# A change to a kernel

A Trainium2 kernel in raw Bass. Each change is traced through the code before it is run; then its result is given, and at the end why.

## The inputs

From the reference program:

~~~python
kernel_name = 'mk_xattn_ffn_d2_seqx_r8_27bf2f'
~~~

The reference program's inputs, by name, type and shape:

~~~text
x: float32 [4, 256, 128]
ctx_1024: float32 [4, 256, 128]
L0_xattn_Wq: float32 [128, 128]
L0_xattn_bq: float32 [128]
L0_xattn_Wk: float32 [128, 128]
L0_xattn_bk: float32 [128]
L0_xattn_Wv: float32 [128, 128]
L0_xattn_bv: float32 [128]
L0_xattn_Wo: float32 [128, 128]
L0_xattn_bo: float32 [128]
L0_ffn_gate_w1: float32 [128, 128]
L0_ffn_gate_b1: float32 [128]
L0_ffn_gate_w2: float32 [8, 128]
L0_ffn_gate_b2: float32 [8]
L0_ffn_W1: float32 [512, 128]
L0_ffn_b1: float32 [512]
L0_ffn_W2: float32 [128, 512]
L0_ffn_b2: float32 [128]
L0_ffn_TW1: float32 [8, 512, 128]
L0_ffn_Tb1: float32 [8, 512]
L0_ffn_TW2: float32 [8, 128, 512]
L0_ffn_Tb2: float32 [8, 128]
L1_xattn_wq_w: float32 [128, 1024]
L1_xattn_wq_b: float32 [1024]
L1_xattn_wk_w: float32 [128, 1024]
L1_xattn_wk_b: float32 [1024]
L1_xattn_wv_w: float32 [128, 1024]
L1_xattn_wv_b: float32 [1024]
L1_xattn_mk: float32 [1, 128, 1024]
L1_xattn_mv: float32 [1, 128, 1024]
L1_xattn_wo_w: float32 [1024, 128]
L1_xattn_wo_b: float32 [128]
L1_ffn_Wr: float32 [128, 8]
L1_ffn_router_bias: float32 [8]
L1_ffn_Wg: float32 [4, 128, 64]
L1_ffn_Wu: float32 [4, 128, 64]
L1_ffn_Wd: float32 [4, 64, 128]
L1_ffn_conv_w: float32 [4, 1, 128]
L1_ffn_conv_b: float32 [128]
~~~

## The kernel

This version passes the check below. Parts that the changes do not touch are left out, as marked.

~~~python
from contextlib import ExitStack
import numpy as np
import concourse.bass as bass
from concourse import mybir
F32 = mybir.dt.float32
BF16 = mybir.dt.bfloat16
ALU = mybir.AluOpType
ACT = mybir.ActivationFunctionType
AX = mybir.AxisListType
P = 128
B, S, D = 4, 256, 128
T = B * S
NT = T // P
TB = S // P
H = 16
DK0 = D // H
DK1 = 64
MEM = 128
KT1 = (S + MEM) // P
E, F = 8, 512
J = P // E
FC = F // P
EM, EI = 4, 64
KC = 4
EPS = 1e-5
BF16_ONES = float(np.array(0x3F803F80, np.uint32).view(np.float32))
CUBIC = 0.044715
SETS = 4
ROWS0 = P // SETS
PACK = {}
def _pack(name, *widths):
    at = 0
    for key, w in widths:
        PACK[key] = (name, at, w)
        at += w
    return at
N_EARLY = _pack("early", ("wk0", D), ("wv0", D), ("wq0", D), ("ident", P), ("bk0", 1), ("bq0", 1),
                ("gb1", 1), ("gb2", 1), ("b1", FC), ("bq1", H // 2), ("bk1", H // 2), ("convw", KC))
N_LATE = _pack("late", ("wo0", D), ("pick", 2 * 32), ("gw1", D), ("gw2", P),
               ("delta", J), ("w1", F), ("w2", FC * D), ("tb1", F), ("tb2", D), ("wgu", 2 * EM * EI),
               ("wd", 2 * D), ("wr", E), ("before", E * E))
ROWS = {}
_at = 0
for _k, _w in (("bv0", D), ("bo0", D), ("b2", D), ("bo1", D), ("convb", D), ("rb", E), ("bv1", H * DK1)):
# ... lines 45 to 50 stand in the diff
    def small(kind, key, readers, banks):
        units.append((kind, key, (banks[ring[0] % len(banks)],), readers))
        ring[0] += 1
    def double(kind, key, readers, banks):
        ring[0] += ring[0] % 2
        at = ring[0] % len(banks)
        units.append((kind, key, banks[at:at + 2], readers))
        ring[0] += 2
    def two(kind, key, readers, banks):
        at = ring[0] % len(banks)
        units.append((kind, key, (banks[at], banks[(at + 1) % len(banks)]), readers))
        ring[0] += 2
    def step(kind, key, engines="v"):
        units.append((kind, key, (), engines))
    def place(todo, banks):
        for kind, key, readers in todo:
            if readers in ("", "A"):
                step(kind, key, "a" if readers else "v")
            elif kind == "a1":
                double(kind, key, readers, banks)
            else:
                small(kind, key, readers, banks)
    everything, wide, narrow0, narrow1 = tuple(range(8)), (0, 1, 2, 3, 4, 5), (4, 5, 6, 7), (0, 1, 7)
# ... lines 74 to 91 left out
    def scores(b, g):
        for u in (2 * g, 2 * g + 1):
            at = 2 * (u % 2)
# ... lines 95 to 118 left out
        for key in due[:-1]:
            two("a0", key, "v", narrow0)
        scores(b, g)
        for key in due[-1:]:
# ... lines 123 to 188 left out
    pairs = H // 2
    for c in range(pairs):
        for qt in range(TB):
            double("a1", (0, c, qt), "v", wide)
        place(beside[c], wide)
        if c + 2 < pairs:
            small("q1", (0, c + 2), "a", wide)
    step("parts1", (0,))
    for c in range(3):
        small("q1", (1, c), "a", wide)
    small("t1", (0,), "v", wide)
# ... lines 200 to 224 stand in the diff
        spare = narrow1 if b == B - 1 else narrow1[2:]
        if nb < B:
            double("a1", (nb, nc_, 0), "v", narrow1[:2])
        units.append(("s1", (b, hp), (2, 3, 4, 5), "a"))
        if nb < B:
            double("a1", (nb, nc_, 1), "v", narrow1[:2])
        if hp == pairs - 1 and b + 1 < B:
            step("parts1", (b + 1,))
        if n:
            after(n - 1)
# ... lines 235 to 255 stand in the diff
        place([(kind, (B - 1,), readers)] if kind == "pass" else
              [(kind, (t,), readers) for t in range(NT - TB, NT)], everything)
    return units
def xattn_ffn_kernel(nc, x, ctx_t, early, late, rows, tw1, tw2, wq1, wk1, wv1, wo1, mem_k, mem_v, out):
    units = schedule()
    index, count, read_count, when_read = {}, {}, {}, {}
    last_of_bank, before = {}, []
    for kind, key, banks, readers in units:
        count[kind] = count.get(kind, 0) + 1
        index[kind, key] = (count[kind], banks)
        before.append([last_of_bank.get(k) for k in banks])
        reads = len(banks) if kind == "a0" else 1
        for who in readers or "v":
            read_count[kind, who] = read_count.get((kind, who), 0) + reads
# ... lines 270 to 273 left out
    with ExitStack() as ctx:
        def sb(name, shape, dt=F32):
            return ctx.enter_context(nc.sbuf_tensor(name, shape, dt))
        sems = {}
        def sem(name):
            if name not in sems:
                sems[name] = ctx.enter_context(nc.semaphore(name))
            return sems[name]
        psum = ctx.enter_context(nc.psum_tensor("psum", [P, 8, 512], F32))
        scores1 = psum[:, 2:6, :].rearrange("p (j b) n -> p j (b n)", j=2)[:, :, 0:KT1 * S]
        r_q = sb("r_q", [P, 2 * H * S])
# ... lines 285 to 287 left out
        r_w = sb("r_w", [P, 6144])
        r_v = sb("r_v", [P, NT * H * DK1])
        tw_sb = [r_q[:, i * 4096:(i + 1) * 4096] for i in (1, 0)]
        pairs, keys = H // 2, S + MEM
# ... lines 292 to 300 left out
        wq1_sb, wk1_sb, wv1_sb, wo1_sb = (r_w[:, i * 1024:(i + 1) * 1024] for i in range(4))
        pick_max = r_w[:, 4096:4096 + pairs * P // 2].bitcast(BF16).rearrange("p (c m) -> p c m", c=pairs)
# ... lines 303 to 305 left out
        ct1 = [r_o[:, i * 2048:(i + 1) * 2048].rearrange("p (c s) -> p c s", c=H // 2) for i in range(2)]
        ff_u = [r_o[:, b * 1024:(b + 1) * 1024] for b in range(B)]
        ff_y = [r_q[:, 4096 + b * 1024:4096 + (b + 1) * 1024] for b in range(B)]
        sums1 = r_k[:, 6144:8192]
        out_and_sums = r_ko[:, 6144:12288].rearrange("p (n c s) -> p n c s", n=3, s=S)
        inverse1 = r_q[:, 4096:6144].rearrange("p (c s) -> p c s", s=S)
# ... lines 312 to 318 stand in the diff
            "p (t i j) -> p t i j", t=TB, i=E) for i in range(2))
        ctx_sb = sb("ctx_sb", [P, T])
        early_sb = sb("early_sb", [P, N_EARLY])
        late_sb = sb("late_sb", [P, N_LATE])
        rows_sb = sb("rows_sb", [P, N_ROWS])
        def pk(key, p=P):
            name, at, w = PACK[key]
            return (early_sb if name == "early" else late_sb)[0:p, at:at + w]
        xs = [sb("x0_sb", [P, NT, D]), sb("x1_sb", [P, NT, D]), sb("x2_sb", [P, NT, D])]
        xs.append(xs[0])
        xb = xs
        xn = sb("xn", [P, NT, D])
        xt = sb("xt", [P, T])
        stats = sb("stats", [P, NT, 6])
# ... lines 333 to 337 left out
        nm0 = sb("nm0", [P, 3, TB, P])
        bias0 = sb("bias0", [P, SETS, 2])
        ident_bf = sb("ident_bf", [P, P], BF16)
        nm_part1 = sb("nm_part1", [P, TB, 2, DK1], BF16)
        nmt1 = sb("nmt1", [P, 2, S], BF16)
        pick_sum = sb("pick_sum", [P, 2, pairs])
        rden1 = sb("rden1", [P, 2, S])
        rden0 = rden1[:, 0, :]
        ones64 = sb("ones64", [P, DK1])
        hsum = sb("hsum", [P, B])
        gate_relu = rden1[:, 1, :]
        gcol = sb("gcol", [P, B])
        gwide = sb("gwide", [P, B, P])
        gdiag = sb("gdiag", [P, B, J])
# ... lines 352 to 358 stand in the diff
        inverse_rows = nc.dram_tensor("inverse_rows", [2, 2048], F32).ap()
        def row(key):
# ... lines 361 to 369 stand in the diff
            n, banks = index[kind, key]
            eng.wait_ge(sem(kind + "_filled"), n)
            return banks[0]
        def bank(n, cols=slice(0, 512), parts_=slice(0, P)):
            return psum[parts_, n, cols]
# ... lines 375 to 378 left out
        def _(sp):
            sp.dma_start(xs[0][:, 0:TB, :], x_tiles[:, 0:TB, :]).then_inc(sem("x_first_loaded"), 16)
            sp.dma_start(early_sb[:, :], early).then_inc(sem("early_loaded"), 16)
            sp.dma_start(ctx_sb[:, 0:S], ctx_t[:, 0:S]).then_inc(sem("ctx_first_loaded"), 16)
            sp.wait_ge(sem("bias0_cleared"), 1)
            at = PACK["bk0"][1]
            biases = early[:, at:at + 2].rearrange("(g j d) n -> j d g n", j=SETS, d=DK0)
            at = PACK["ident"][1]
            for j in range(SETS):
                rows_ = ROWS0 * j
                sp.dma_start(bias0[rows_:rows_ + DK0, :, :], biases[j]).then_inc(sem("bias0_loaded"), 16)
                sp.dma_start(bias0[rows_ + DK0:rows_ + DK0 + SETS, :, :].rearrange("p g n -> p (g n)"),
                             early[0:2 * SETS:2, at:at + 2 * SETS]).then_inc(sem("bias0_loaded"), 16)
            sp.dma_start(xs[0][:, TB:NT, :], x_tiles[:, TB:NT, :]).then_inc(sem("x_loaded"), 16)
            sp.dma_start(ctx_sb[:, S:T], ctx_t[:, S:T]).then_inc(sem("ctx_loaded"), 16)
            sp.dma_start(rows_sb[:, :], rows.broadcast_to([P, N_ROWS])).then_inc(sem("rows_loaded"), 16)
            sp.dma_start(late_sb[:, :], late).then_inc(sem("late_loaded"), 16)
            sp.dma_start(wv1_sb, wv1).then_inc(sem("wv1_loaded"), 16)
            half = tw_sb[0].shape[1] // 2
            for i, w in enumerate((tw1, tw2)):
                for j in range(2):
                    sp.dma_start(tw_sb[i][:, j * half:(j + 1) * half], w[:, j * half:(j + 1) * half]).then_inc(
                        sem("tw_loaded"), 16)
                if i == 0:
                    sp.dma_start(wk1_sb, wk1).then_inc(sem("wk1_loaded"), 16)
            sp.dma_start(wq1_sb, wq1).then_inc(sem("wq1_loaded"), 16)
            sp.dma_start(wo1_sb, wo1).then_inc(sem("wo1_loaded"), 16)
            for i in range(2):
                sp.wait_ge(sem("s0_filled"), (B - 1 + i) * 8)
                for j in range(2):
                    sp.dma_start(kb[i][j * DK1:(j + 1) * DK1, :, S:keys], mem_k[:, j::2, :]).then_inc(
# ... lines 410 to 430 stand in the diff
                sp.dma_start(out_tiles[:, t, :], xs[1][:, t, :]).then_inc(sem("out_stored"), 16)
            sp.wait_ge(sem("out_stored"), 16 * NT)
        @block.tensor
        def _(pe):
            def matmul(o, w, m, start=True, stop=True):
                return nc.tensor.matmul(o, w, m, start=start, stop=stop, skip_group_check=True)
# ... lines 437 to 446 left out
            def v0_(o, half):
                for t in range(4):
                    at = half * 512 + t * P
                    mm = matmul(bank(o, slice(t * P, (t + 1) * P)), ctx_sb[:, at:at + P], pk("wv0"))
                return mm
            def transposes(layer, o, b):
                pe.wait_ge(sem("xn_ready"), layer * B + b + 1)
# ... lines 454 to 465 left out
            def row_group(u, j):
                at = ROWS0 * (2 * (u % 2) + j)
                return u // 2, slice(at, at + ROWS0)
            def a0(o, b, u):
                for kind in ("q0", "k0"):
                    who = "v" if kind == "q0" and b == 0 else "a"
                    pe.wait_ge(sem(f"{kind}_read_{who}"), when_read[kind, (b, u // 4), who])
# ... lines 473 to 534 left out
            def merge(i, o, k):
# ... lines 536 to 538 left out
                for n in range(8):
                    at = (k * 8 + n) * P if i == 0 else (n * FC + k) * P
# ... lines 541 to 576 left out
            def a1(o, b, c, qt):
                for kind in ("qk",) if b >= 2 else ("q1", "k1"):
                    pe.wait_ge(sem(f"{kind}_read_a"), when_read[kind, (b, c), "a"])
# ... lines 580 to 592 left out
            def s1(o, b, c):
# ... lines 594 to 597 left out
                for j in range(2):
                    matmul(bank(o + 2 * j).rearrange("p (k s) -> p k s", k=2), pick_max[rows_[j], c, :],
                           nmt1[rows_[j], b % 2, :].unsqueeze(1).to_broadcast([DK1, 2, S]), stop=False)
# ... lines 601 to 606 left out
                                    qa[b % 2][rows_[j], c, :], start=False)
                return mm
            def o1(o, b, hp):
                pe.wait_ge(sem("s1_read_a"), pairs * b + hp + 1)
# ... lines 611 to 617 stand in the diff
                        w = v1[:, b * TB + kt] if kt < TB else mem_v_sb
                        matmul(bank(o, out_at, slice(j * DK1, (j + 1) * DK1)), w[:, h * DK1:(h + 1) * DK1],
                               p1[:, (H * b + h) % 4, kt, :], start=(kt == 0), stop=(kt == KT1 - 1))
                pe.wait_ge(sem("key_sum_ready"), pairs * b + hp + 1)
                for j in range(2):
                    mm = matmul(bank(o, sum_at, slice(j * DK1, (j + 1) * DK1)), ones64[:, :],
                                key_sum[:, hp % 2, j, :])
                return mm
# ... lines 626 to 648 stand in the diff
                    mm = nc.tensor.transpose(bank(o, slice(c * P, (c + 1) * P)), hid[t % 2][:, c * P:(c + 1) * P],
                                             ident)
                return mm
# ... lines 652 to 660 stand in the diff
                                pk("wd")[:, c * D:(c + 1) * D], start=False, stop=(c == 1))
                return mm
            emit = {
                "k0": k0, "v0": v0_, "q0": q0, "a0": a0, "t0": t0, "s0": s0, "o0": o0, "d0": d0, "w0": w0,
                "v1": v1_, "k1": k1, "g1": g1, "gc": gc, "mb": mb, "u1": u1, "y1": y1, "q1": q1, "qk": qk, "a1": a1, "t1": t1,
                "s1": s1, "o1": o1, "w1": w1, "rt": rt, "gu": gu, "ht": ht, "f3": f3,
# ... lines 667 to 670 left out
            for (kind, key, banks, _), earlier in zip(units, before):
# ... lines 672 to 678 left out
        def _(act):
            def done(ins, kind):
                return ins.then_inc(sem(kind + "_read_a"), 1)
            act.wait_ge(sem("early_loaded"), 16)
            act.wait_ge(sem("pads_cleared"), 1)
            def spread(to, of):
                nc.scalar.activation(to.rearrange("p g (j r) -> p g j r", j=SETS)[:, :, :, 0:DK0],
                                     of.rearrange("p (g j d) -> p g j d", g=SETS, j=SETS), ACT.Copy).then_inc(
# ... lines 687 to 689 left out
            for kind, key, banks, readers in units:
# ... lines 691 to 693 left out
                if kind in ("k0", "q0"):
                    b, i = key
                    to, bias = (k0_sb, bias0[:, :, 0]) if kind == "k0" else (q0_sb, bias0[:, :, 1])
                    if b == 0:
                        act.wait_ge(sem("bias0_loaded"), 2 * SETS * 16)
                    for j in range(2):
                        g = 2 * i + j
                        ins = nc.scalar.activation(to[:, b, g, :], bank(o, slice(j * S, (j + 1) * S)), ACT.Identity,
                                                   bias=bias[:, g:g + 1])
                    done(ins, kind)
                elif kind in ("xt0", "xt1", "xt2", "xt3"):
                    layer, b = int(kind[2]), key[0]
                    if layer == 1:
                        act.wait_ge(sem("q0_filled"), 2 * (b + 1))
                    if layer == 2:
                        act.wait_ge(sem("u1_filled"), 2 * (b + 1))
# ... lines 710 to 716 stand in the diff
                    if n >= 4:
                        act.wait_ge(sem("o0_filled"), (n - 4) // 2 + 1)
                    nc.scalar.activation(p0[:, n % 4].rearrange("p j k s -> p j (k s)"), psum[:, o:o + 2, :], ACT.Exp,
                                         scale=float(DK0) ** -0.5).then_inc(sem("s0_read_a"), 1)
                elif kind == "o0":
# ... lines 722 to 724 left out
                    nc.scalar.activation(u0[b % 2][:, g * S:(g + 1) * S], bank(o, slice(0, S)),
                                         ACT.Copy).then_inc(sem("o0_read_a"), 1)
# ... lines 727 to 732 left out
                elif kind in ("k1", "q1"):
# ... lines 734 to 738 left out
                    to = (kb if kind == "k1" else qa)[b % 2]
                    bias = pk("bk1" if kind == "k1" else "bq1")
                    done(nc.scalar.activation(to[:, c, 0:S], bank(o, slice(0, S)), ACT.Identity,
                                              bias=bias[:, c:c + 1]), kind)
                elif kind == "qk":
                    b, c = key
                    act.wait_ge(sem("s1_filled"), index["s1", (b - 2, c)][0])
                    nc.scalar.activation(qa[b % 2][:, c, :], bank(o, slice(0, S)), ACT.Identity,
                                         bias=pk("bq1")[:, c:c + 1])
                    done(nc.scalar.activation(kb[b % 2][:, c, 0:S], bank(o, slice(S, 2 * S)), ACT.Identity,
                                              bias=pk("bk1")[:, c:c + 1]), kind)
                elif kind == "u1":
# ... lines 751 to 755 left out
                    for j in range(2):
                        c = 2 * c2 + j
                        of = bank(o, slice(j * S, (j + 1) * S))
                        nc.scalar.activation(ff_u[b][:, c * S:(c + 1) * S], of, ACT.Identity, bias=mb1[:, c, b:b + 1])
                        ins = nc.scalar.activation(ff_y[b][:, c * S:(c + 1) * S], of, ACT.Square,
                                                   bias=mb1_root[:, c, b:b + 1], scale=CUBIC ** 0.5)
                    ins.then_inc(sem("u1_read_a"), 1)
                elif kind == "tanh":
                    b = key[0]
                    act.wait_ge(sem("cubic_ready"), b + 1)
                    nc.scalar.activation(ff_y[b], ff_y[b], ACT.Tanh,
                                         scale=0.7978845608028654).then_inc(sem("tanh_ready"), 1)
                elif kind == "s1":
                    b, c = key
                    n = pairs * b + c
                    if n >= 2:
                        act.wait_ge(sem("o1_filled"), n - 1)
                    elif n == 0:
                        act.wait_ge(sem("y1_filled"), B)
                    at = 2 * (n % 2)
                    nc.scalar.activation(p1[:, at:at + 2].rearrange("p n k s -> p n (k s)"), scores1, ACT.Exp,
                                         scale=float(DK1) ** -0.5).then_inc(sem("s1_read_a"), 1)
                elif kind == "o1":
                    b, c = key
                    if b == 0 and c == 0:
                        act.wait_ge(sem("y1_filled"), B)
                    if b and c == 0:
                        act.wait_ge(sem("sums1_gathered"), 2 * 16 * b)
                    if b >= 2 and c == 0:
                        act.wait_ge(sem("w1_filled"), b - 1)
                    done(nc.scalar.activation(out_and_sums[:, 0:2 + b % 2:1 + b % 2, c, :],
# ... lines 787 to 794 stand in the diff
                        act.wait_ge(sem("gu_read_v"), t - 1)
                    nc.scalar.activation(gu_t[t % 2], bank(o, slice(0, 256)), ACT.Tanh,
                                         scale=0.5).then_inc(sem("gu_read_a"), 1)
                elif kind == "ht":
# ... lines 799 to 801 left out
                    nc.scalar.activation(hidt[t % 2], bank(o, slice(0, 256)), ACT.Copy).then_inc(sem("ht_read_a"), 1)
        @block.gpsimd
        def _(pool):
            steps = [0]
            def then(ins):
                steps[0] += 1
                ins.then_inc(sem("pool_step"), 1)
                pool.wait_ge(sem("pool_step"), steps[0])
# ... lines 810 to 813 left out
            def inverse_root(layer, b):
                if layer * B + b:
                    pool.wait_ge(sem("rstd_ready"), layer * B + b)
                t = slice(b * TB, (b + 1) * TB)
                pool.wait_ge(sem("mv_ready"), layer * B + b + 1)
# ... lines 819 to 830 left out
            pool.wait_ge(sem("early_loaded"), 16)
            spots = ident.rearrange("p (j r n c) -> p j r n c", j=2, n=2, c=pairs)[:, :, 0]
            for j in range(2):
                then(nc.gpsimd.tensor_tensor(pick_sum[:, j, :], spots[:, j, 0, :], spots[:, j, 1, :], ALU.add))
            then(nc.gpsimd.tensor_tensor(pick_sum[:, 0, :], pick_sum[:, 0, :], pick_sum[:, 1, :], ALU.add))
            nc.gpsimd.tensor_copy(pick_max, pick_sum[:, 0, :].unsqueeze(2).to_broadcast([P, pairs, P])).then_inc(
                sem("pick_max_ready"), 1)
# ... lines 838 to 843 stand in the diff
                ins.then_inc(sem("bias_added"), 1)
            for b in range(B):
                pool.wait_ge(sem("xn_ready"), b + 1)
                add_bias(0, b, "bo0")
            for b in range(B):
                inverse_root(1, b)
                pool.wait_ge(sem("xn_ready"), B + b + 1)
                add_bias(1, b, "b2")
            for b in range(B):
# ... lines 853 to 864 stand in the diff
                add_bias(3, b, "convb")
                pool.wait_ge(sem("bias_added"), 3 * B + b + 1)
            pool.wait_ge(sem("y1_filled"), B)
            for b in range(B):
                for hp in range(H // 2):
                    pair = pairs * b + hp
                    pool.wait_ge(sem("s1_read_a"), pair + 1)
                    if pair >= 2:
                        pool.wait_ge(sem("o1_filled"), pair - 1)
                    n = 2 * (pair % 2)
# ... lines 875 to 896 stand in the diff
            def then(ins):
                steps[0] += 1
                ins.then_inc(sem("vector_step"), 1)
                dve.wait_ge(sem("vector_step"), steps[0])
            def signal(ins, kind):
                return ins.then_inc(sem(kind + "_read_v"), 1)
            def moments(layer, b):
                src = xs[layer]
                for t in range(b * TB, (b + 1) * TB):
                    ins = nc.vector.bn_stats(stats[:, t, :], src[:, t, :])
                then(ins)
                for t in range(b * TB, (b + 1) * TB):
                    ins = nc.vector.bn_aggr(mv[:, t, :], stats[:, t, :])
                ins.then_inc(sem("mv_ready"), 1)
            def normalise(layer, b):
                dve.wait_ge(sem("rstd_ready"), layer * B + b + 1)
                if layer:
                    dve.wait_ge(sem(f"xt{layer - 1}_filled"), b + 1)
                for t in range(b * TB, (b + 1) * TB):
                    ins = nc.vector.tensor_scalar(xn[:, t, :], xs[layer][:, t, :], mv[:, t, 0:1], rstd[:, t:t + 1],
                                                  ALU.subtract, ALU.mult)
                ins.then_inc(sem("xn_ready"), 1)
            def cubic(b):
                dve.wait_ge(sem("u1_read_a"), 2 * b + 2)
                nc.vector.scalar_tensor_tensor(ff_y[b], ff_y[b], 1.0, ff_u[b], ALU.add, ALU.mult).then_inc(
                    sem("cubic_ready"), 1)
            def gate(b):
                dve.wait_ge(sem("tanh_ready"), b + 1)
                nc.vector.scalar_tensor_tensor(ff_y[b], ff_y[b], 1.0, ff_u[b], ALU.add, ALU.mult).then_inc(
# ... lines 926 to 935 stand in the diff
                then(nc.vector.tensor_tensor(cmp_eq, other, mine, ALU.is_equal))
                then(nc.vector.tensor_tensor(cmp_eq.rearrange("p t i j -> p t (i j)"),
                                             cmp_eq.rearrange("p t i j -> p t (i j)"),
                                             pk("before").unsqueeze(1).to_broadcast([P, TB, E * E]), ALU.mult))
                then(nc.vector.tensor_tensor(cmp_gt.rearrange("p t i j -> p (t i j)"),
# ... lines 941 to 955 stand in the diff
                of, to = xt[:, b * S:(b + 1) * S], conv[:, b * S:(b + 1) * S]
                then(nc.vector.tensor_scalar(to, of, pk("convw")[:, KC - 1:KC], None, ALU.mult))
                for k in range(KC - 1):
                    back = KC - 1 - k
                    ins = nc.vector.scalar_tensor_tensor(to[:, back:], of[:, 0:S - back], pk("convw")[:, k:k + 1],
                                                         to[:, back:], ALU.mult, ALU.add)
                    if k < KC - 2:
                        then(ins)
                ins.then_inc(sem("conv_ready"), 1)
            def pass_through(b):
# ... lines 966 to 971 stand in the diff
                for t in range(b * TB, (b + 1) * TB):
                    ins = nc.vector.tensor_scalar(xn[:, t, :], xn[:, t, :], 0.0, router[:, 3, t, EM + 3:EM + 4],
                                                  ALU.max, ALU.mult)
                then(ins)
                nc.vector.tensor_tensor(xs[2][:, both, :], xs[2][:, both, :], xn[:, both, :], ALU.add).then_inc(
                    sem("pass_ready"), 1)
            for kind, key, banks, readers in units:
# ... lines 979 to 981 left out
                if kind == "moments":
                    layer, b = key
                    if layer:
# ... lines 985 to 1000 left out
                elif kind == "v0":
# ... lines 1002 to 1004 left out
                    for t in range(4):
                        ins = nc.vector.tensor_tensor(
# ... lines 1007 to 1009 left out
                    ins.then_inc(sem("v0_read_v"), 1)
# ... lines 1011 to 1016 left out
                elif kind == "a0":
                    b, u = key
                    g, at = u // 2, ROWS0 * 2 * (u % 2) + DK0 + u // 2
# ... lines 1020 to 1029 left out
                elif kind == "t0":
# ... lines 1031 to 1036 left out
                    if b == 0 and part == 0:
                        nc.vector.tensor_copy(ident_bf[:, :], ident).then_inc(sem("ident_ready"), 1)
# ... lines 1039 to 1046 left out
                elif kind in ("w0", "w1"):
                    b, layer = key[0], 0 if kind == "w0" else 2
                    dve.wait_ge(sem("bias_added"), layer * B + b + 1)
# ... lines 1050 to 1055 left out
                elif kind == "v1":
                    t, half = key
                    cols = slice(half * 512, (half + 1) * 512)
# ... lines 1059 to 1061 left out
                elif kind == "gc":
# ... lines 1063 to 1065 left out
                    for b in range(B):
                        ins = nc.vector.tensor_scalar(gdiag[:, b, :], pk("delta"), gcol[:, b:b + 1], None, ALU.mult)
                    ins.then_inc(sem("gdiag_ready"), 1)
                    for b in range(B):
                        ins = nc.vector.tensor_scalar(gwide[:, b, :], ident, 0.0, gcol[:, b:b + 1], ALU.mult, ALU.add)
                    then(ins)
                    ins = nc.vector.tensor_scalar(gwide[:, :, :].rearrange("p b n -> p (b n)"),
# ... lines 1073 to 1109 left out
                elif kind == "parts1":
                    b = key[0]
                    high, low = (nm_part1[:, :, :, n * pairs:(n + 1) * pairs] for n in range(2))
                    dve.wait_ge(sem("a1_read_v"), TB * pairs * (b + 1))
# ... lines 1114 to 1117 left out
                    then(nc.vector.tensor_copy(high, neg_max1[:, b % 2]))
                    nc.vector.tensor_tensor(low, neg_max1[:, b % 2], high, ALU.subtract).then_inc(
                        sem("nm_part1_ready"), 1)
                elif kind == "t1":
                    b = key[0]
                    if b >= 2:
                        dve.wait_ge(sem("s1_filled"), index["s1", (b - 2, pairs - 1)][0])
                    signal(nc.vector.tensor_copy(nmt1[:, b % 2, :], bank(o, slice(0, P)).bitcast(BF16)), kind)
# ... lines 1126 to 1132 stand in the diff
                    signal(nc.vector.tensor_tensor(ct1[b % 2][:, hp, :], bank(o, slice(0, S)), rd, ALU.mult), "o1")
                elif kind == "inverse1":
                    b = key[0]
                    dve.wait_ge(sem("sums1_gathered"), 2 * 16 * (b + 1))
# ... lines 1137 to 1142 stand in the diff
                    dve.wait_ge(sem("gu_read_a"), t + 1)
                    then(nc.vector.scalar_tensor_tensor(w, gt, 1.0, bank(o, slice(0, 256)), ALU.add, ALU.mult))
                    if t >= 2:
                        dve.wait_ge(sem("hid_ready"), t - 1)
                    signal(nc.vector.tensor_tensor(w, w, bank(o, slice(256, 512)), ALU.mult), kind)
                elif kind == "weigh":
                    t = key[0]
                    dve.wait_ge(sem("route_ready"), t // TB + 1)
                    dve.wait_ge(sem("gu_read_v"), t + 1)
# ... lines 1152 to 1160 stand in the diff
                    dve.wait_ge(sem("pass_ready"), t // TB + 1)
                    y = xs[1][:, t, :]
                    signal(nc.vector.tensor_tensor(y, bank(o, slice(0, D)), xs[2][:, t, :], ALU.add), kind)
def _layout(inp):
    g = {k: np.ascontiguousarray(np.asarray(v)) for k, v in inp.items()}
    def cols(v, n=P):
        return np.ascontiguousarray(v.reshape(-1, n).T)
    f_order = np.arange(F).reshape(J, F // J).T.reshape(-1)
    pack = {}
    pack["wk0"], pack["wv0"], pack["wq0"] = (g[f"L0_xattn_W{c}"].T for c in "kvq")
    pack["ident"] = np.eye(P, dtype=np.float32)
    pack["bk0"], pack["bq0"] = cols(g["L0_xattn_bk"]), cols(g["L0_xattn_bq"])
    pack["gb1"] = cols(g["L0_ffn_gate_b1"])
# ... lines 1174 to 1189 left out
    tb1, tb2 = np.zeros((P, F), np.float32), np.zeros((P, D), np.float32)
# ... lines 1191 to 1196 left out
    pack["before"] = np.tile(np.tril(np.ones((E, E), np.float32), -1).reshape(1, -1), (P, 1))
# ... lines 1198 to 1215 left out
def kernel(**inputs):
# ... lines 1217 to 1220 left out
    for name, a in _layout(inputs).items():
        a = np.ascontiguousarray(a)
        arrays[f"in_{name}"] = a
        args.append(nc.dram_tensor(f"in_{name}", a.shape, F32, kind="ExternalInput").ap())
    args.append(nc.dram_tensor("out_x", (T, D), F32, kind="ExternalOutput").ap())
# ... lines 1226 to 1228 left out
~~~

## The check

Each version is built for the chip and then run in the instruction-level simulator with its race detector on. The run must end, and the outputs must be finite and agree with the reference within bounds. A version can fail by a data race, a semaphore race, a deadlock, NaN or inf, wrong values, a read of memory that it has not written, or a refusal by the build. The simulator fills memory that was never written with NaN and refuses most reads of bytes that still belong to an earlier tile.

## Change 1, to the kernel above

~~~diff
--- before.py
+++ after.py
@@ -45,6 +45,8 @@
     ROWS[_k] = (_at, _w)
     _at += _w
 N_ROWS = _at
+def in_group(b, c):
+    return c < (H // 4 if b == B - 1 else H // 2 - 2)
 def schedule():
     units = []
     ring = [0]
@@ -200,25 +202,23 @@
     for qt in range(TB):
         double("a1", (1, 0, qt), "v", wide)
     def last_layer(b):
+        rest = [("weigh", (2 * b,), ""), ("weigh", (2 * b + 1,), ""), ("ht", (2 * b,), "a"), ("ht", (2 * b + 1,), "a"),
+                ("pass", (b,), "")]
         return [[("xt3", (b,), "a")],
-                [("rt", (b,), "a"), ("conv", (b,), ""), ("gu", (2 * b,), "av")],
+                [("rt", (b,), "a"), ("gu", (2 * b,), "av"), ("conv", (b,), "")],
                 [("route", (b,), ""), ("gu", (2 * b + 1,), "av")],
-                [("weigh", (2 * b,), ""), ("weigh", (2 * b + 1,), "")],
-                [("ht", (2 * b,), "a"), ("ht", (2 * b + 1,), "a"), ("pass", (b,), "")],
-                [("f3", (2 * b,), "v")], [("f3", (2 * b + 1,), "v")]]
-    last_layer_from = (0, 3, 8)
-    finishing = [[] for _ in range(3 * pairs)]
-    for i, first in enumerate(last_layer_from):
-        for n, todo in enumerate(last_layer(i)):
-            finishing[first + n] += todo
-    finishing[pairs + 3] = sum(finishing[pairs + 3:], [])
+                rest[:3], rest[3:] + [("f3", (2 * b,), "v")], [("f3", (2 * b + 1,), "v")]]
+    finishing = {}
+    for b in range(B - 1):
+        for i, todo in enumerate(last_layer(b)):
+            finishing[pairs * (b + 1) + 4 + i] = todo
     def after(n):
         b, c = divmod(n, pairs)
-        if b == B - 1:
+        if in_group(b, c):
+            units.append(("o1", (b, c), (6,), "a"))
+        else:
             units.append(("o1", (b, c), (6,), ""))
             step("head_out", (b, c))
-        else:
-            units.append(("o1", (b, c), (6,), "a"))
     for n in range(B * pairs):
         b, hp = divmod(n, pairs)
         nb, nc_ = divmod(n + pairs + 1, pairs)
@@ -235,21 +235,26 @@
         fb, fc = divmod(n + pairs + 3, pairs)
         if fb < B:
             small("qk" if fb > 1 else "q1", (fb, fc), "a", spare)
-        if b == B - 1:
-            place(finishing[hp], narrow1)
         if hp == pairs - 1 and b + 1 < B:
             small("t1", (b + 1,), "v", spare)
+        place(finishing.get(n, []), spare)
+        if hp == 7 and b < B - 1:
+            step("inverse1", (b,))
+        if hp == 6 and b == B - 1:
+            step("inverse1", (b,))
         if hp == 1 and b:
-            step("inverse1", (b - 1,))
-        if hp == 6 and b:
+            for i in range(3):
+                step("scale", (b - 1, i))
+        if hp == 2 and b:
             small("w1", (b - 1,), "v", spare)
-        if hp == 7 and b:
+        if hp == 3 and b:
             step("norm", (3, b - 1))
-    for todo in finishing[pairs:pairs + 3]:
-        place(todo, narrow1)
+    for i in range(2):
+        step("scale", (B - 1, i))
     after(B * pairs - 1)
-    place(finishing[pairs + 3], narrow1)
     small("w1", (B - 1,), "v", narrow1)
+    for n in range(B * pairs, B * pairs + 2):
+        place(finishing[n], narrow1)
     step("norm", (3, B - 1))
     place([("xt3", (B - 1,), "a"), ("rt", (B - 1,), "a"), ("route", (B - 1,), "")], everything)
     for kind, readers in (("gu", "av"), ("weigh", ""), ("ht", "a"), ("pass", ""), ("f3", "v")):
@@ -312,7 +317,6 @@
         mem_v_sb = r_p[:, 4 * KT1 * S:4 * KT1 * S + H * DK1]
         v0 = r_v[:, 0:NT * H * 32].rearrange("p (t h e) -> p t h e", t=NT, h=H)
         v1 = r_v[:, :].rearrange("p (t n) -> p t n", t=NT)
-        hid, hidt, gu_t, gu_w = ([r_q[:, n * 512 + i * 256:n * 512 + (i + 1) * 256] for i in range(2)] for n in range(4))
         conv = r_q[:, 6144:6144 + T]
         router = r_q[:, 7168:7168 + 4 * NT * E].rearrange("p (n t e) -> p n t e", n=4, t=NT)
         cmp_gt, cmp_eq = (r_q[:, 7424 + i * TB * E * E:7424 + (i + 1) * TB * E * E].rearrange(
@@ -352,7 +356,13 @@
         mb1 = sb("mb1", [P, FC, B])
         mb1_root = sb("mb1_root", [P, FC, B])
         key_sum = late_sb[:, PACK["w1"][1]:PACK["w1"][1] + 4 * S].rearrange("p (n j s) -> p n j s", n=2, j=2)
+        spare_w = [r_w[:, 4608 + i * 256:4864 + i * 256] for i in range(6)]
+        hid, hidt, gu_t = spare_w[0:2], spare_w[2:4], spare_w[4:6]
+        gu_w = [late_sb[:, PACK["tb1"][1] + i * 256:PACK["tb1"][1] + (i + 1) * 256] for i in range(2)]
         rank = sb("rank", [P, NT, E])
+        half_bias = sb("half_bias", [P, E])
+        xt_last = r_v[:, 0:S + 4]
+        taps = [r_v[:, 512 + k * P:512 + (k + 1) * P] for k in range(KC)]
         cw_sum = sb("cw_sum", [P, 2, NT])
         stay = sb("stay", [P, NT])
         sums_c, inverse_c = sb("sums_c", [P, 32]), sb("inverse_c", [P, 32])
@@ -361,9 +371,9 @@
             at, w = ROWS[key]
             return rows_sb[:, at:at + w]
         ident = pk("ident")
-        def o1_columns(b):
+        def o1_columns(b, c):
             first, second = slice(0, S), slice(S, 2 * S)
-            return (first, second) if b == B - 1 else (second, first)
+            return (second, first) if in_group(b, c) else (first, second)
         def nm_buffer(b, part):
             return 2 if (b, part) == (0, 1) else b % 2
         def ready(eng, kind, *key):
@@ -410,21 +420,23 @@
                         sem("mem_k_loaded"), 16)
             sp.wait_ge(sem("y1_filled"), B)
             sp.dma_start(mem_v_sb, mem_v).then_inc(sem("memv_loaded"), 16)
-            for b in range(B - 1):
-                sp.wait_ge(sem("o1_read_a"), pairs * (b + 1))
+            for b in range(B):
+                group = sum(in_group(b, c) for c in range(pairs))
+                sp.wait_ge(sem("o1_read_a"), when_read["o1", (b, group - 1), "a"])
+                blocks, cols = group * S // 32, slice(0, group * S)
                 for j in range(2):
-                    sp.dma_start(sums_c[j * DK1:(j + 1) * DK1, :],
-                                 sums1[j * DK1:j * DK1 + 1, :].rearrange("p (n x) -> p n x", x=32)).then_inc(
+                    sp.dma_start(sums_c[j * DK1:j * DK1 + blocks, :],
+                                 sums1[j * DK1:j * DK1 + 1, cols].rearrange("p (n x) -> p n x", x=32)).then_inc(
                                      sem("sums1_gathered"), 16)
                 sp.wait_ge(sem("inverse1_ready"), b + 1)
                 sp.dma_start(inverse_rows.rearrange("j (n x) -> (j n) x", x=32), inverse_c[:, :]).then_inc(
                     sem("inverse1_written"), 16)
                 sp.wait_ge(sem("inverse1_written"), 16 * (b + 1))
                 if b:
-                    sp.wait_ge(sem("ct1_scaled"), 4 * b)
+                    sp.wait_ge(sem("ct1_scaled"), 3 * b)
                 for j in range(2):
-                    sp.dma_start(r_q[j * DK1:(j + 1) * DK1, 4096:6144],
-                                 inverse_rows[j:j + 1, :].broadcast_to([DK1, 2048])).then_inc(
+                    sp.dma_start(r_q[j * DK1:(j + 1) * DK1, 4096:4096 + group * S],
+                                 inverse_rows[j:j + 1, cols].broadcast_to([DK1, group * S])).then_inc(
                                      sem("inverse1_loaded"), 16)
             for t in range(NT):
                 sp.wait_ge(sem("f3_read_v"), t + 1)
@@ -611,7 +623,7 @@
                 if b == 0 and hp == 0:
                     pe.wait_ge(sem("memv_loaded"), 16)
                     pe.wait_ge(sem("ones64_ready"), 1)
-                out_at, sum_at = o1_columns(b)
+                out_at, sum_at = o1_columns(b, hp)
                 for kt in range(KT1):
                     for j in range(2):
                         h = 2 * hp + j
@@ -626,23 +638,27 @@
             def w1(o, b):
                 pe.wait_ge(sem("wo1_loaded"), 16)
                 for c in range(H // 2):
-                    if b == B - 1:
-                        pe.wait_ge(sem("o1_read_v"), c + 1)
+                    if in_group(b, c):
+                        pe.wait_ge(sem("ct1_scaled"), 3 * b + c // 2 + 1)
                     else:
-                        pe.wait_ge(sem("ct1_scaled"), 4 * b + c // 2 + 1)
+                        pe.wait_ge(sem("o1_read_v"), when_read["o1", (b, c), "v"])
                     for t in range(TB):
                         mm = matmul(bank(o, slice(t * P, (t + 1) * P)), ct1[b % 2][:, c, t * P:(t + 1) * P],
                                     wo1_sb[:, c * D:(c + 1) * D], start=(c == 0 and t == 0),
                                     stop=(c == H // 2 - 1))
                 return mm
+            def xt3_tile(t):
+                if t < NT - TB:
+                    return xt[:, t * P:(t + 1) * P]
+                at = KC + (t - NT + TB) * P
+                return xt_last[:, at:at + P]
             def rt(o, b):
                 pe.wait_ge(sem("xt3_read_a"), b + 1)
                 for t in range(TB):
-                    at = (b * TB + t) * P
-                    mm = matmul(bank(o, slice(t * E, (t + 1) * E)), xt[:, at:at + P], pk("wr"))
+                    mm = matmul(bank(o, slice(t * E, (t + 1) * E)), xt3_tile(b * TB + t), pk("wr"))
                 return mm
             def gu(o, t):
-                return matmul(bank(o), xt[:, t * P:(t + 1) * P], pk("wgu"))
+                return matmul(bank(o), xt3_tile(t), pk("wgu"))
             def ht(o, t):
                 pe.wait_ge(sem("hid_ready"), t + 1)
                 for c in range(2):
@@ -652,9 +668,12 @@
             def f3(o, t):
                 if t < NT - TB:
                     pe.wait_ge(sem("conv_ready"), t // TB + 1)
+                    matmul(bank(o, slice(0, D)), conv[:, t * P:(t + 1) * P], ident, stop=False)
                 else:
-                    pe.wait_ge(sem("last_conv_ready"), 1)
-                matmul(bank(o, slice(0, D)), conv[:, t * P:(t + 1) * P], ident, stop=False)
+                    pe.wait_ge(sem("taps_ready"), 1)
+                    for k in range(KC):
+                        at = k + 1 + (t - NT + TB) * P
+                        matmul(bank(o, slice(0, D)), xt_last[:, at:at + P], taps[k], start=(k == 0), stop=False)
                 pe.wait_ge(sem("ht_read_a"), t + 1)
                 for c in range(2):
                     mm = matmul(bank(o, slice(0, D)), hidt[t % 2][:, c * P:(c + 1) * P],
@@ -710,7 +729,11 @@
                     if layer == 3:
                         kind2 = "qk" if b >= 2 else "q1"
                         act.wait_ge(sem(kind2 + "_filled"), index[kind2, (b, H // 2 - 1)][0])
-                    done(nc.scalar.activation(xt[:, b * S:(b + 1) * S], bank(o, slice(0, S)), ACT.Copy), kind)
+                    to = xt[:, b * S:(b + 1) * S]
+                    if layer == 3 and b == B - 1:
+                        act.wait_ge(sem("taps_ready"), 1)
+                        to = xt_last[:, KC:KC + S]
+                    done(nc.scalar.activation(to, bank(o, slice(0, S)), ACT.Copy), kind)
                 elif kind == "s0":
                     b, u = key
                     n = 8 * b + u
@@ -787,8 +810,13 @@
                                               bank(o).rearrange("p (n s) -> p n s", n=2), ACT.Copy), kind)
                 elif kind == "rt":
                     b = key[0]
-                    nc.scalar.activation(router[:, 0, b * TB:(b + 1) * TB].rearrange("p t e -> p (t e)"),
-                                         bank(o, slice(0, TB * E)), ACT.Tanh, scale=0.5).then_inc(sem("rt_read_a"), 1)
+                    tiles = slice(b * TB, (b + 1) * TB)
+                    nc.scalar.activation(router[:, 0, tiles].rearrange("p t e -> p (t e)"), bank(o, slice(0, TB * E)),
+                                         ACT.Tanh, scale=0.5).then_inc(sem("rt_read_a"), 1)
+                    act.wait_ge(sem("rt_read_a"), b + 1)
+                    act.wait_ge(sem("half_bias_ready"), 1)
+                    nc.scalar.activation(router[:, 2, tiles], router[:, 0, tiles], ACT.Copy, bias=0.5,
+                                         scale=0.5).then_inc(sem("sigmoid_ready"), 1)
                 elif kind == "gu":
                     t = key[0]
                     if t >= 2:
@@ -838,6 +866,7 @@
             nc.gpsimd.memset(nm_part1[:, :, :, :].rearrange("p t j n -> p (t j n)"), 0.0).then_inc(
                 sem("nm_part1_cleared"), 1)
             pool.wait_ge(sem("rows_loaded"), 16)
+            nc.gpsimd.tensor_scalar(half_bias[:, :], row("rb"), 0.5, None, ALU.add).then_inc(sem("half_bias_ready"), 1)
             def add_bias(layer, b, key):
                 for t in range(b * TB, (b + 1) * TB):
                     ins = nc.gpsimd.tensor_tensor(xb[layer][:, t, :], xs[layer][:, t, :], row(key), ALU.add)
@@ -853,12 +882,12 @@
                 inverse_root(2, b)
                 pool.wait_ge(sem("xn_ready"), 2 * B + b + 1)
                 add_bias(2, b, "bo1")
-            def scale(b, i):
-                pool.wait_ge(sem("inverse1_loaded"), 2 * 16 * (b + 1))
-                pool.wait_ge(sem("o1_read_a"), pairs * (b + 1))
-                cs = slice(2 * i, 2 * i + 2)
-                nc.gpsimd.tensor_tensor(ct1[b % 2][:, cs, :], ct1[b % 2][:, cs, :], inverse1[:, cs, :],
-                                        ALU.mult).then_inc(sem("ct1_scaled"), 1)
+            def prepare_taps():
+                pool.wait_ge(sem("o1_filled"), pairs * (B - 2) + 1)
+                pool.wait_ge(sem("early_loaded"), 16)
+                for k in range(KC):
+                    then(nc.gpsimd.tensor_scalar(taps[k], ident, pk("convw")[:, k:k + 1], None, ALU.mult))
+                nc.gpsimd.memset(xt_last[:, 0:KC], 0.0).then_inc(sem("taps_ready"), 1)
             def finish_layer(b):
                 inverse_root(3, b)
                 pool.wait_ge(sem("xn_ready"), 3 * B + b + 1)
@@ -875,22 +904,11 @@
                     to = key_sum[:, pair % 2]
                     then(nc.gpsimd.tensor_tensor(to, p1[:, n:n + 2, 0, :], p1[:, n:n + 2, 1, :], ALU.add))
                     nc.gpsimd.tensor_tensor(to, to, p1[:, n:n + 2, 2, :], ALU.add).then_inc(sem("key_sum_ready"), 1)
-                    if b and hp in (4, 5):
-                        for i in (2 * hp - 8, 2 * hp - 7):
-                            scale(b - 1, i)
-                    if b and hp == 6:
+                    if b and hp == 2:
                         finish_layer(b - 1)
+                    if b == B - 1 and hp == 5:
+                        prepare_taps()
             finish_layer(B - 1)
-            pool.wait_ge(sem("xt3_read_a"), B)
-            of, to, term = xt[:, T - S:T], conv[:, T - S:T], key_sum[:, 0, 0, :]
-            then(nc.gpsimd.tensor_scalar(to, of, pk("convw")[:, KC - 1:KC], None, ALU.mult))
-            for k in range(KC - 1):
-                back = KC - 1 - k
-                then(nc.gpsimd.tensor_scalar(term, of, pk("convw")[:, k:k + 1], None, ALU.mult))
-                ins = nc.gpsimd.tensor_tensor(to[:, back:], to[:, back:], term[:, 0:S - back], ALU.add)
-                if k < KC - 2:
-                    then(ins)
-            ins.then_inc(sem("last_conv_ready"), 1)
         @block.vector
         def _(dve):
             steps = [0]
@@ -926,10 +944,11 @@
                     sem("ffy_ready"), 1)
             def routing(b):
                 tiles = slice(b * TB, (b + 1) * TB)
-                s, biased, chosen, cw = (router[:, i, tiles] for i in range(4))
+                tanh, biased, s, cw = (router[:, i, tiles] for i in range(4))
                 dve.wait_ge(sem("rt_read_a"), b + 1)
-                then(nc.vector.tensor_scalar(s, s, 0.5, 0.5, ALU.mult, ALU.add))
-                then(nc.vector.tensor_tensor(biased, s, row("rb").unsqueeze(1).to_broadcast([P, TB, E]), ALU.add))
+                dve.wait_ge(sem("half_bias_ready"), 1)
+                then(nc.vector.scalar_tensor_tensor(biased, tanh, 0.5, half_bias[:, :].unsqueeze(1).to_broadcast(
+                    [P, TB, E]), ALU.mult, ALU.add))
                 other = biased.unsqueeze(2).to_broadcast([P, TB, E, E])
                 mine = biased.unsqueeze(3).to_broadcast([P, TB, E, E])
                 nc.vector.tensor_tensor(cmp_gt, other, mine, ALU.is_gt)
@@ -941,15 +960,13 @@
                                              cmp_gt.rearrange("p t i j -> p (t i j)"),
                                              cmp_eq.rearrange("p t i j -> p (t i j)"), ALU.add))
                 then(nc.vector.tensor_reduce(rank[:, tiles], cmp_gt, AX.X, ALU.add))
-                then(nc.vector.tensor_scalar(chosen, rank[:, tiles], 1.5, None, ALU.is_lt))
-                then(nc.vector.tensor_tensor(cw, s, chosen, ALU.mult))
+                dve.wait_ge(sem("sigmoid_ready"), b + 1)
+                then(nc.vector.scalar_tensor_tensor(cw, rank[:, tiles], 1.5, s, ALU.is_lt, ALU.mult))
                 total, inverse = cw_sum[:, 0, tiles], cw_sum[:, 1, tiles]
                 then(nc.vector.tensor_reduce(total, cw, AX.X, ALU.add))
                 then(nc.vector.tensor_scalar(total, total, 1e-9, None, ALU.add))
                 then(nc.vector.reciprocal(inverse, total))
-                then(nc.vector.tensor_tensor(cw, cw, inverse.unsqueeze(2).to_broadcast([P, TB, E]), ALU.mult))
-                nc.vector.tensor_tensor(stay[:, tiles], cw[:, :, EM], cw[:, :, EM + 2], ALU.add)
-                nc.vector.tensor_scalar(cw[:, :, 0:EM], cw[:, :, 0:EM], 0.5, None, ALU.mult).then_inc(
+                nc.vector.tensor_tensor(cw, cw, inverse.unsqueeze(2).to_broadcast([P, TB, E]), ALU.mult).then_inc(
                     sem("route_ready"), 1)
             def convolve(b):
                 dve.wait_ge(sem("xt3_read_a"), b + 1)
@@ -966,6 +983,8 @@
                 dve.wait_ge(sem("route_ready"), b + 1)
                 dve.wait_ge(sem("bias_added"), 3 * B + b + 1)
                 both = slice(b * TB, (b + 1) * TB)
+                then(nc.vector.tensor_tensor(stay[:, both], router[:, 3, both, EM], router[:, 3, both, EM + 2],
+                                             ALU.add))
                 for t in range(b * TB, (b + 1) * TB):
                     nc.vector.scalar_tensor_tensor(xs[2][:, t, :], xn[:, t, :], stay[:, t:t + 1], xs[3][:, t, :],
                                                    ALU.mult, ALU.add)
@@ -1126,7 +1145,9 @@
                 elif kind == "head_out":
                     b, hp = key
                     o = ready(dve, "o1", b, hp)
-                    if hp == 0:
+                    if b == 0:
+                        dve.wait_ge(sem("y1_filled"), B)
+                    if b >= 2:
                         dve.wait_ge(sem("w1_filled"), b - 1)
                     rd = rden1[:, hp % 2, :]
                     then(nc.vector.reciprocal(rd, bank(o, slice(S, 2 * S))))
@@ -1137,6 +1158,13 @@
                     if b:
                         dve.wait_ge(sem("inverse1_written"), 16 * b)
                     nc.vector.reciprocal(inverse_c[:, :], sums_c[:, :]).then_inc(sem("inverse1_ready"), 1)
+                elif kind == "scale":
+                    b, i = key
+                    dve.wait_ge(sem("inverse1_loaded"), 2 * 16 * (b + 1))
+                    dve.wait_ge(sem("o1_read_a"), when_read["o1", (b, 2 * i + 1), "a"])
+                    cs = slice(2 * i, 2 * i + 2)
+                    nc.vector.tensor_tensor(ct1[b % 2][:, cs, :], ct1[b % 2][:, cs, :], inverse1[:, cs, :],
+                                            ALU.mult).then_inc(sem("ct1_scaled"), 1)
                 elif kind == "gu":
                     t = key[0]
                     gt, w = gu_t[t % 2], gu_w[t % 2]
@@ -1152,9 +1180,9 @@
                     if t >= 2:
                         dve.wait_ge(sem("ht_filled"), t - 1)
                     w = gu_w[t % 2]
-                    nc.vector.tensor_tensor(
-                        hid[t % 2].rearrange("p (e i) -> p e i", e=EM), w.rearrange("p (e i) -> p e i", e=EM),
-                        router[:, 3, t, 0:EM].unsqueeze(2).to_broadcast([P, EM, EI]), ALU.mult).then_inc(
+                    nc.vector.scalar_tensor_tensor(
+                        hid[t % 2].rearrange("p (e i) -> p e i", e=EM), w.rearrange("p (e i) -> p e i", e=EM), 0.5,
+                        router[:, 3, t, 0:EM].unsqueeze(2).to_broadcast([P, EM, EI]), ALU.mult, ALU.mult).then_inc(
                             sem("hid_ready"), 1)
                 elif kind == "f3":
                     t = key[0]
~~~

### Trace

1. The diff, hunk by hunk.
- `in_group(b, c)`: true for c < 6 when b < 3, and for c < 4 when b = 3.
- Schedule: `finishing` becomes a dict keyed by n. `inverse1` moves to hp 7 (hp 6 for b = 3). Three `scale` steps go at hp 1, w1 at hp 2, norm at hp 3. The last batch gets two scale steps.
- `hid`, `hidt`, `gu_t` move to `r_w` 4608..6144, and `gu_w` to the `tb1` columns. `half_bias`, `xt_last` and `taps` are new.
- `o1_columns` takes c.
- SP: the gather and broadcast loop runs for 4 batches over `group` pairs. `ct1_scaled` is now 3 per batch.
- PE: w1 waits are split, `xt3_tile` is added, and the last f3 uses tap matmuls.
- ACT: xt3 of the last batch goes to `xt_last`, and rt adds a sigmoid.
- Pool: `half_bias` and `prepare_taps` are added. The scales and the last convolution are removed.
- DVE: changes to routing, stay, head_out waits, the new scale step, and weigh with 0.5.

2. Does the `finishing` dict cover every entry? `last_layer` returns six entries. b = 0 takes keys 12..17, b = 1 takes 20..25, and b = 2 takes 28..33. The main loop ends at n = 31, and `for n in range(B * pairs, B * pairs + 2)` places 32 and 33. All are placed once. The order is weigh, weigh, ht, then ht, pass, f3, and each f3(t) follows ht(t).

3. Do the split outputs reach the right columns? For an in-group pair, `o1_columns` gives out = second and sum = first. ACT copies both through `out_and_sums[:, 0:2 + b % 2:1 + b % 2, c, :]`. Slot 0 is `r_ko` 6144, which takes sums, and slot 1 or 2 takes ct1. That agrees with `sums1`. Outside the group the output is first and the sum second, and head_out reads `slice(S, 2 * S)` for the reciprocal and `slice(0, S)` for the product. Consistent.

4. Do the `ct1_scaled` counts agree? Batches 0, 1 and 2 give 3 each, 9 in all, and batch 3 gives 2, reaching 11. w1 waits for `3 * b + c // 2 + 1`: for b = 0, c = 5 that is 3, and for b = 3, c = 3 that is 11. SP waits `3 * b` before overwriting `inverse1`: 3, 6, 9. All reachable.

5. Can the inverse chain deadlock? For b = 0, o1 (0, 5) is scheduled at n = 6 and inverse1 at the end of n = 7. SP waits for `when_read["o1", (0, 5), "a"]`, then gathers. DVE waits `2 * 16 * (b + 1)` = 32, computes, and SP writes and loads. DVE reaches scale(0, i) at n = 9 and waits for the load. Nothing in that chain waits for later DVE work. For b = 3, the last in-group pair is (3, 3), ready at n = 28, and inverse1 comes at n = 30. No cycle.

6. What does the gather write now? At b = 0, `group` = 6, so `blocks = group * S // 32` = 1536 / 32 = 48. The destination is `sums_c[j * DK1:j * DK1 + blocks, :]`: rows 0..47 for j = 0 and rows 64..111 for j = 1. The old gather wrote 64 rows for each j, 128 in all. Source and destination sizes match, 1536 elements each.

7. Who reads `sums_c`? The DVE step is unchanged: `nc.vector.reciprocal(inverse_c[:, :], sums_c[:, :])`. It reads all 128 rows, 48..63 and 112..127 included. Does anything write those 32 rows first? `sums_c` is its own allocation, `sb("sums_c", [P, 32])`, so no earlier buffer overlays it. The diff holds no memset of it. The only printed writer is the SP gather: batches 1 and 2 write 48 rows again, and batch 3 writes 32. The first read, at b = 0, therefore meets memory that nothing printed has written. Some lines of setup and Pool code are left out, so a memset there cannot be excluded. The earlier version filled every row by DMA and had no use for one.

8. Could those values be harmless? The later broadcast takes only `inverse_rows[j:j + 1, cols]`, columns 0..1535, so the bad rows do not reach ct1. But the reciprocal reads that unwritten memory directly, and `inverse_c[:, :]` is what goes whole into `inverse_rows`. The offence is the read itself, even though the final output would be unaffected.

9. Is `xt_last` sound? It is `r_v` 0..260, and the taps are 512..1024, all inside v1 tile 0, which only batch 0 reads. `prepare_taps` waits `o1_filled` at `pairs * (B - 2) + 1` = 17, so all 16 o1 units of batches 0 and 1 are done. ACT waits `taps_ready` before writing columns 4..260. Tap k of the first tile starts at k + 1. Output s needs input s - (3 - k), at column 4 + s - 3 + k = s + k + 1. That is right, and the zeros in 0..3 cover the left edge.

10. Are the relocated buffers free? `pick_max` occupies `r_w` 4096..4608, `spare_w` starts at 4608, and 4608 + 6 * 256 = 6144 ends at the allocation. `gu_w` uses 512 columns of `tb1`, and `key_sum` uses w1 and w2 only (1024 columns). Any other users of `r_w` 4608..6144 would be in omitted lines.

11. Routing: `half_bias` = rb + 0.5, so biased = 0.5 * tanh + 0.5 + rb, as before. ACT writes slot 2 after waiting `rt_read_a`, and DVE waits `sigmoid_ready` before using it. The 0.5 on the weights moves into weigh, and stay is built in pass from unhalved columns 4 and 6. Values hold.

12. Weighing: the schedule, counts, columns and taps close. The remaining finding is the full-height reciprocal over a gather that fills 96 of 128 rows, met in batch 0 on every schedule. No race or deadlock was found ahead of it. The forecast is a read of never-written memory in `inverse1`. It could be labelled as NaN on the way, since the fill is NaN, but the cause is the unwritten read.

Verdict before the run: it reads memory that it has not written, or goes out of bounds (chance of passing: 9 in 100).

### Result

The version read memory that it had not written, or went out of bounds.

~~~text
RuntimeError: Attempt to read data for sbuf tensor sums_c (id: 44) accessed memory that's partially uninitialized
~~~

## Trying a fix

Steps 6 to 8 found it: `sums_c` in the message is the [P, 32] buffer; the batch 0 gather fills rows 0..47 and 64..111, and the full-height reciprocal of `inverse1` also reads 48..63 and 112..127. A one-time fill with 1.0 supplies them and keeps their reciprocals finite.

~~~diff
--- before.py
+++ after.py
@@ -422,4 +422,5 @@
             sp.dma_start(mem_v_sb, mem_v).then_inc(sem("memv_loaded"), 16)
             for b in range(B):
+                sp.wait_ge(sem("sums_c_set"), 1)
                 group = sum(in_group(b, c) for c in range(pairs))
                 sp.wait_ge(sem("o1_read_a"), when_read["o1", (b, group - 1), "a"])
@@ -867,4 +868,5 @@
                 sem("nm_part1_cleared"), 1)
             pool.wait_ge(sem("rows_loaded"), 16)
+            nc.gpsimd.memset(sums_c[:, :], 1.0).then_inc(sem("sums_c_set"), 1)
             nc.gpsimd.tensor_scalar(half_bias[:, :], row("rb"), 0.5, None, ALU.add).then_inc(sem("half_bias_ready"), 1)
             def add_bias(layer, b, key):
@@ -1158,4 +1160,5 @@
                     if b:
                         dve.wait_ge(sem("inverse1_written"), 16 * b)
+                    dve.wait_ge(sem("sums_c_set"), 1)
                     nc.vector.reciprocal(inverse_c[:, :], sums_c[:, :]).then_inc(sem("inverse1_ready"), 1)
                 elif kind == "scale":
~~~

The fill writes all 128 rows before SP may gather, and the reciprocal waits for both, so every row it reads is written and `inverse_c` is full before its DMA. The new semaphore is raised once early in Pool's stream, behind nothing that depends on SP's gather, so it adds no cycle. The main risk is a second fault hidden behind the first, in the moved buffers whose other users are in left-out lines. Chance of passing: 77 in 100.

The patched version passed the check.

The run confirms that filling `sums_c` once removes the unwritten read and that no second fault shows in the simulator; the patched version was not run on a chip. The patch cures the fault and keeps the whole change, at the price of one small Pool memset. The added `dve.wait_ge(sem("sums_c_set"), 1)` is redundant: the wait for `sums1_gathered` already follows SP's wait. Limiting the reciprocal and the `inverse_rows` store to gathered rows was another way, untested.

## Why change 1 failed

The deciding rule is the check's own: unwritten memory may not be read by an instruction like this reciprocal, even where the result is discarded. Before the change each of the two gather DMAs filled 64 partitions, which covered everything that the reciprocal reads.

By the code a chip would not be harmed, though this was not run. The never-written rows land in columns 1536..2047 of `inverse_rows`, which no batch loads back, so the patch's fill makes the read legal and changes no output. The Trainium skill's VectorE page says that each partition lane is an independent pipeline, so they cannot disturb the others.

The trace in hindsight. The forecast was right. Steps 6 and 7 decided it, and both hold. Step 7 left one doubt, a clearing memset in omitted lines; the message settles that none filled all of those rows, and the patched version adds one. Step 8's finding that the bad values stay out of `ct1` holds on recount. Step 10 left any other users of `r_w` 4608..6144 to omitted lines; the failing run does not settle that, but the patched version keeps that placement and passed in the simulator.

To carry over. When a change narrows the transfer that fills a buffer, recount the partitions written so far, by this or any earlier write, against every later read of that buffer. A full-height operation left in place also reads the rows that nothing has written, even if their results are discarded.
